# A change to a kernel

A Trainium2 kernel in Tile. Each change is traced through the code before it is run; then its result is given, and at the end why.

## The inputs

From the reference program:

~~~python
kernel_name = 'mk_gnn_resnorm_d1_gnn_r8_db2771'
_drawn_inputs = setup_inputs
def setup_inputs(seed: int=0):
    np.random.seed(seed)
    _w = jnp.asarray
    def _rec_inputs():
        import jax
        import jax.numpy as jnp
        _gk = jax.random.key(seed)
        x = -0.000202 + 1 * jax.random.normal(jax.random.fold_in(_gk, 1), (6250, 128), jnp.float32)
        _s = jax.random.randint(jax.random.fold_in(_gk, 2), (100000,), 0, 6250, jnp.int32)
        _d = jax.random.randint(jax.random.fold_in(_gk, 3), (100000,), 0, 6250, jnp.int32)
        _loop = jnp.arange(6250, dtype=jnp.int32)
        src = jnp.concatenate([_s, _d, _loop])
        dst = jnp.concatenate([_d, _s, _loop])
        _o = jnp.argsort(dst, stable=True)
        src = src[_o]
        dst = dst[_o]
        edge_attr_128 = -6.47781e-05 + 0.999943 * jax.random.normal(jax.random.fold_in(_gk, 11), (206250, 128), jnp.float32)
        return (x, src, dst, edge_attr_128)
    x, src, dst, edge_attr_128 = _rec_inputs()
    def _L0_gnn_setup():
        import jax, jax.numpy as jnp
        import numpy as np
        N_NODES = 6250
        N_EDGES = 200000
        DIM_H = 128
        N_HEADS = 8
        OUT_DIM = DIM_H // N_HEADS
        key = jax.random.key(seed)
        ks = jax.random.split(key, 7)
        scale = 1.0 / np.sqrt(DIM_H)
        return {'h': jax.random.normal(ks[0], (N_NODES, DIM_H), dtype=jnp.float32), 'edge_attr': jax.random.normal(ks[1], (N_EDGES, DIM_H), dtype=jnp.float32), 'WQ': jax.random.normal(ks[2], (DIM_H, DIM_H), dtype=jnp.float32) * scale, 'WK': jax.random.normal(ks[3], (DIM_H, DIM_H), dtype=jnp.float32) * scale, 'WV': jax.random.normal(ks[4], (DIM_H, DIM_H), dtype=jnp.float32) * scale, 'WE': jax.random.normal(ks[5], (DIM_H, DIM_H), dtype=jnp.float32) * scale, 'edge_index': jax.random.randint(ks[6], (2, N_EDGES), 0, N_NODES, dtype=jnp.int64)}
    _L0_gnn_all = _L0_gnn_setup()
    _L0_gnn_in = {k: v for k, v in _L0_gnn_all.items() if k in ('WQ', 'WK', 'WV', 'WE')}
    del _L0_gnn_all
    return {'x': x, 'src': src, 'dst': dst, 'edge_attr_128': edge_attr_128, 'L0_gnn_WQ': _L0_gnn_in['WQ'], 'L0_gnn_WK': _L0_gnn_in['WK'], 'L0_gnn_WV': _L0_gnn_in['WV'], 'L0_gnn_WE': _L0_gnn_in['WE']}
def setup_inputs(seed=0):
    import zlib
    import numpy as np
    out = dict(_drawn_inputs(seed))
    spreads = {}
    factors = {}
    for name, (base, spread) in spreads.items():
        noise = np.random.default_rng([zlib.crc32(name.encode()), seed]).standard_normal(out[name].shape)
        drawn = base * np.exp(spread * noise) if base else spread * noise
        out[name] = jnp.asarray(drawn.astype(out[name].dtype))
    for name, factor in factors.items():
        out[name] = (out[name] * factor).astype(out[name].dtype)
    return out
~~~

## The kernel

This version passes the check below. Parts that the changes do not touch are left out, as marked.

~~~python
from contextlib import ExitStack
import concourse.bass as bass
import concourse.tile as tile
from concourse import mybir
from concourse.bass import ds
from concourse._compat import with_exitstack
F32 = mybir.dt.float32
I32 = mybir.dt.int32
BF16 = mybir.dt.bfloat16
U8 = mybir.dt.uint8
AF = mybir.ActivationFunctionType
ALU = mybir.AluOpType
AX = mybir.AxisListType
P = 128
N, E, D, H, DH = 6250, 206250, 128, 8, 16
NT = (E + P - 1) // P
EPAD = NT * P
B = 4
G = 4
HW = 64
QUAD = 4
STEPS = 16
DRIFT = 24
MW = D + H
CH = 8
GB = 11
XB = 12
LOCK = XB + 6
STEP = 3
GLEAD = 2
OHB = 5
TAIL = 8
LAST = NT - TAIL
QL = N // P
HEAD = 132
NG = (NT + G - 1) // G
AHEAD = 2
EB = 5
SLAG = 2
WT = 8
RC = 16
NJ = (NT + WT - 1) // WT
QW = 42
QP = 3
QROWS = QP * QW
QLOOK = 3
QREG = 16
COL0 = 24
COLP = (7, 3)
COLA = (8, 11)
COLV = (8, 5)
COLL = 8
RING = 4096
SUMS = 12
XT_AT = RING + P
NB = (N + P - 1) // P
def cut_batches():
    out, t = [], 0
    while t < NT:
        k = B
        if t >= NT - TAIL:
            k = 2 if NT - t > 3 else 1
        out.append(range(t, t + k))
        t += k
    return out
def column_tiles():
    last = LAST // B - 1
    n = (last - 2 - COL0 + COLL) * COLP[1] // COLP[0]
    return [B * min(COL0 + k * COLP[0] // COLP[1], last - (n - 1 - k)) + B - 1 for k in range(n)]
def window_of(t):
    return (t // (QUAD * G), STEPS * (t // G % QUAD)) if t < LAST else (NT, HW)
def first_node(k):
    return (QUAD * k * G * N + NT // 2) // NT - DRIFT
def window_start(t):
    k, at = window_of(t)
    return (QL * P if k == NT else first_node(k)) + at
def q_built(j):
    return min(NB, (j * N // NJ + 3 * P - 1) // P)
@with_exitstack
def edge_attention(ctx: ExitStack, tc: tile.TileContext, x, xT, srcT, srcC, dstT, dstB, dst0, bnd, lo, eaT,
                   wq, wkv, we, out, kv, qtab, qs, relD):
    nc = tc.nc
    cp = ctx.enter_context(tc.tile_pool(name="const", bufs=1))
    spread = cp.tile([P, 2 * N + 2], F32, name="xT_sb")
    xT_sb = spread[:, 1:2 * N + 1].rearrange("p (n z) -> p n z", z=2)[:, :, 0]
    C0 = min(NT, HEAD)
    src_sb = [cp.tile([P, C0], I32, name="src0"), cp.tile([P, max(1, NT - C0)], I32, name="src1")]
    nc.sync.dma_start(src_sb[0], srcT[:, :C0])
    wkv_sb = cp.tile([D, 2 * D], F32, name="wkv_sb")
    nc.scalar.dma_start(wkv_sb, wkv)
    NX = 12
# ... lines 92 to 94 left out
    wq_sb = cp.tile([D, D], F32, name="wq_sb")
    we_sb = cp.tile([D, D], F32, name="we_sb")
    nc.scalar.dma_start(we_sb, we)
    nc.scalar.dma_start(wq_sb, wq)
    dst_sb = cp.tile([P, NT], I32, name="dst_sb")
    rel = dst_sb.bitcast(F32)
    ones = cp.tile([P, 1], F32, name="ones")
    nc.vector.memset(ones, 1.0)
    iota_f = cp.tile([P, P], F32, name="iota_f")
    shift = cp.tile([P, 3 * P], F32, name="shift")
    ident = cp.tile([P, P], F32, name="ident")
    onehots = [cp.tile([P, HW + 2 * B * P], F32, name=f"onehot{i}") for i in range(OHB)]
    cnt_i = cp.tile([1, 1], I32, name="cnt_i")
    batches = cut_batches()
    nbat = len(batches)
    col_batches = [t // B for t in column_tiles()]
    col_half = (len(col_batches) + 1) // 2
    col_at = cp.tile([col_half, 2, P], I32, name="col_at")
    def src_col(t):
        return src_sb[0][:, t:t + 1] if t < C0 else src_sb[1][:, t - C0:t - C0 + 1]
    with ExitStack() as fast:
        ip = fast.enter_context(tc.tile_pool(name="init", bufs=1))
        nc.scalar.dma_start(dst_sb[:, :C0], dstT[:, :C0])
        lo_sb = ip.tile([P, NG], I32, name="lo_sb")
        nc.scalar.dma_start(lo_sb, lo)
        io_i = ip.tile([P, 3 * P], I32, name="io_i")
        nc.gpsimd.iota(io_i, pattern=[[1, 3 * P]], base=-P, channel_multiplier=-1)
        io2 = ip.tile([P, P], I32, name="io2")
# ... lines 123 to 129 left out
        dB_sb = [ip.tile([P, WT * P], I32, name="dB_sb", bufs=1)]
        nc.scalar.dma_start(dB_sb[0][:min(P, NJ)], dstB[:min(P, NJ)])
        bnd_c = ip.tile([P, (NJ + P - 1) // P], I32, name="bnd_c")
        nc.scalar.dma_start(bnd_c, bnd[1:].rearrange("o (g p) -> p (o g)", p=P))
        starts = ip.tile([1, NJ], I32, name="starts")
        nc.scalar.dma_start(starts, dst0)
        bnd_r = ip.tile([1, NJ], I32, name="bnd_r")
# ... lines 137 to 139 left out
        third = ip.tile([P, 1], I32, name="third")
        nc.gpsimd.iota(third, pattern=[[0, 1]], base=0, channel_multiplier=21846)
        nc.vector.tensor_scalar(third, third, 16, None, op0=ALU.arith_shift_right)
        node = ip.tile([P, 1], F32, name="node")
        nc.vector.tensor_copy(node, third)
        cn = ip.tile([P, 16], F32, name="cn")
        nc.vector.memset(cn, 0.0)
        counts = []
        def count(rows, cl, vals, hi):
            nc.vector.tensor_scalar(cl, vals, 0.0, float(hi), op0=ALU.max, op1=ALU.min)
            nc.vector.tensor_tensor(cl, cl, vals, op=ALU.is_equal)
            nc.vector.tensor_reduce(cn[:rows, len(counts):len(counts) + 1], cl, axis=AX.X, op=ALU.add)
            counts.append(rows)
        def from_window(i):
            a, k = i * P, min(P, NJ - i * P)
            if i == len(dB_sb):
                dB_sb.append(ip.tile([P, WT * P], I32, name="dB_sb", bufs=1))
                nc.sync.dma_start(dB_sb[i][:k], dstB[a:a + k])
            d = dB_sb[i]
            w = ip.tile([P, 1], F32, name="wq0", bufs=2)
            nc.vector.tensor_tensor(w[:k], d[:k, :1], bnd_c[:k, i:i + 1], op=ALU.min)
            r = ip.tile([P, WT * P], BF16, name="relq", bufs=1)
            nc.vector.tensor_scalar(r[:k], d[:k], w[:k], None, op0=ALU.subtract)
            nc.sync.dma_start(relD[a:a + k], r[:k])
            cl = wp.tile([P, WT * P], F32, name="clq", tag="kvst", bufs=2)
# ... lines 165 to 181 left out
        def late_loads():
            if NT > C0:
                nc.sync.dma_start(src_sb[1], srcT[:, C0:])
                nc.sync.dma_start(dst_sb[:, C0:], dstT[:, C0:])
        def count_inside():
            W = 4 * 2 * D
            for a in range(0, NT, W):
                e = min(NT, a + W)
                cl = wp.tile([P, W], F32, name="cl", tag="kvst", bufs=2)[:, :e - a]
                count(P, cl, rel[:, a:e], HW - 1)
            nc.vector.tensor_reduce(cn[:, :1], cn, axis=AX.X, op=ALU.add)
            pc = psT.tile([1, 1], F32, name="pc", tag="oT")
            nc.tensor.matmul(pc, cn[:, :1], ones, start=True, stop=True)
            nc.vector.tensor_copy(cnt_i, pc)
        gp = fast.enter_context(tc.tile_pool(name="gather", bufs=GB))
        ep = fast.enter_context(tc.tile_pool(name="edges", bufs=EB))
        wp = fast.enter_context(tc.tile_pool(name="work", bufs=3))
        sp = fast.enter_context(tc.tile_pool(name="sums", bufs=7))
        psE = fast.enter_context(tc.tile_pool(name="psE", bufs=1, space=bass.MemoryType.PSUM))
        psQ = fast.enter_context(tc.tile_pool(name="psQ", bufs=1, space=bass.MemoryType.PSUM))
        psT = fast.enter_context(tc.tile_pool(name="psT", bufs=2, space=bass.MemoryType.PSUM))
        psA = fast.enter_context(tc.tile_pool(name="psA", bufs=2, space=bass.MemoryType.PSUM))
        psX = fast.enter_context(tc.tile_pool(name="psX", bufs=1, space=bass.MemoryType.PSUM))
        iota_p = psX.tile([P, HW], F32, name="iota_p")
        exp_p = psX.tile([P, B, H], F32, name="exp_p")
        nc.vector.tensor_copy(iota_p, iota_f[:, :HW])
        def pair_bank(i, name, shape):
            pool, tag = ((psE, "eps"), (psT, "oT"), (psQ, "qps"), (psT, "oT"))[i % 4]
            return pool.tile(shape, F32, name=name, tag=tag)
        KB = 4
        def table(b0):
            st = wp.tile([P, KB, 2 * D], F32, name="kvst", bufs=2)
            blocks = range(b0, min(NB, b0 + KB))
            for b in blocks:
                n = min(P, N - b * P)
                ps = pair_bank(b, "kvacc", [P, 2 * D])
                made = nc.tensor.matmul(ps[:n], xT_sb[:, b * P:b * P + n], wkv_sb,
                                        start=True, stop=True)
                if b % 2:
                    nc.vector.tensor_copy(st[:n, b - b0, :], ps[:n])
                else:
                    nc.scalar.copy(st[:n, b - b0, :], ps[:n])
            full = [b for b in blocks if (b + 1) * P <= N]
            if full:
                nc.sync.dma_start(
                    kv[b0 * P:(b0 + len(full)) * P].rearrange("(b p) f -> p b f", p=P),
                    st[:, :len(full), :])
            if len(full) < len(blocks):
                b = blocks[-1]
                nc.sync.dma_start(kv[b * P:N], st[:N - b * P, b - b0, :])
            return made
        manual = []
        xbs, stores, norms, pending, ready, finished, loaded_x = {}, [], [], [], [], [], set()
        built, qwork, loaded, regs, rels = [], [], {}, [], {}
        def q_rows(q):
            n = min(P, N - q * P)
            ps = psT.tile([P, D], F32, name="qrows", tag="oT")
            nc.tensor.matmul(ps[:n], xT_sb[:, q * P:q * P + n], wq_sb, start=True, stop=True)
            yield ps
            st = wp.tile([P, QP, D], BF16, name="qst", bufs=2)
            r1 = wp.tile([P, D], F32, name="qr1", bufs=2)
            yield nc.vector.tensor_copy(st[:n, 0, :], ps[:n])
            yield nc.vector.tensor_tensor(r1[:n], ps[:n], st[:n, 0, :], op=ALU.subtract)
            yield nc.vector.tensor_copy(st[:n, 1, :], r1[:n])
            yield nc.vector.tensor_tensor(st[:n, 2, :], r1[:n], st[:n, 1, :], op=ALU.subtract)
            nc.sync.dma_start(qs[q * P * QP:(q * P + n) * QP].rearrange("(p s) f -> p s f", s=QP), st[:n])
            built.append(q)
        def build_q(until, now):
            while qwork or (now and len(built) < until):
                if not qwork:
                    qwork.append(q_rows(len(built)))
                if next(qwork[0], None) is None:
                    qwork.pop()
                if not now:
                    break
        def load_q(j):
            if j >= NJ or j in loaded:
                return
            if j % QREG == 0:
                regs[:] = nc.values_load_multi_w_load_instructions(
                    starts[0:1, j:min(NJ, j + QREG)], engines=(mybir.EngineType.SP,),
                    min_val=0, max_val=(N - QW) * QP,
                    skip_runtime_bounds_check_because="starts are bounded by bnd")[1]
            loaded[j] = wp.tile([QROWS, D], BF16, name="qw", bufs=QLOOK + 2)
            nc.sync.dma_start(loaded[j], qs[ds(regs[j % QREG], QROWS), :])
        def load_rel(c):
            if c in rels or c * RC >= NT:
                return
            n = min(RC, NT - c * RC) * P
            rels[c] = wp.tile([QROWS, RC * P], BF16, name="relb", bufs=2)
            nc.sync.dma_start(rels[c][:, :n], relD.rearrange("j e -> (j e)")[None, c * RC * P:c * RC * P + n]
                              .to_broadcast([QROWS, n]))
        chunks, aggs, sums, st8, expanded = {}, {}, {}, {}, {}
        def load_chunk(c):
            if c in chunks or c * CH >= NT:
                return
            n = min(CH, NT - c * CH) * P
            tl = ep.tile([P, CH * P], F32, name="ea")
            nc.sync.dma_start(tl[:, :n], eaT[:, c * CH * P:c * CH * P + n])
            chunks[c] = tl
        def ea_tiles(t, n):
            load_chunk(t // CH)
            j = t % CH * P
            return chunks[t // CH][:, j:j + n * P]
        def lag(b):
            return max(STEP, 12 - (b - LOCK) // 40)
        col_tiles, xT_bytes = {}, spread.bitcast(U8)
        used = [0]
        copied, projected = {}, []
        def columns(eng, b, share=1.0):
            size, runs = COLA if eng is nc.scalar else COLV
            first = 0 if eng is nc.scalar else COLA[0] * COLA[1]
            engine = mybir.EngineType.Activation if eng is nc.scalar else mybir.EngineType.DVE
            copy = eng.copy if eng is nc.scalar else eng.tensor_copy
            due = int((b - COL0 + COLL - 1 + share) * runs * COLP[1] / COLP[0] + 1e-6)
            while copied.get(engine, 0) < min(due, len(col_batches) * runs):
                k, j = divmod(copied.get(engine, 0), runs)
                copied[engine] = copied.get(engine, 0) + 1
                if k not in col_tiles:
                    col_tiles[k] = wp.tile([P, P], F32, name="xcol", bufs=4)
                to, j = col_tiles[k].bitcast(U8), first + j * size
                at = nc.values_load_multi_w_load_instructions(
                    col_at[k % col_half:k % col_half + 1, k // col_half, j:j + size], engines=(engine,),
                    min_val=XT_AT, max_val=XT_AT + 8 * (N - 1) + 4,
                    skip_runtime_bounds_check_because="edges name nodes")[1]
                if eng is nc.vector:
                    for c in range(0, size, 2):
                        both = [xT_bytes[:, ds(a - XT_AT, 8)] for a in at[c:c + 2]]
                        eng.tensor_tensor(to[:, 4 * (j + c):4 * (j + c) + 8], *both, op=ALU.bitwise_or)
                    continue
                for c in range(size):
                    copy(to[:, 4 * (j + c):4 * (j + c) + 4], xT_bytes[:, ds(at[c] - XT_AT, 4)])
        def project_columns(b):
            if b not in col_batches:
                return
            g = gathered[b]
            k = col_batches.index(b)
            pk = psT.tile([P, 2 * D], F32, name="colkv", tag="oT")
            nc.tensor.matmul(pk, col_tiles.pop(k), wkv_sb, start=True, stop=True)
            projected.append((g, pk))
        def place_columns():
            while projected:
                g, pk = projected.pop()
                nc.scalar.copy(g[:, B - 1, :], pk)
        def gather(b, made=None):
            rows, f = (x, D) if b < XB else (kv, 2 * D)
            g = gp.tile([P, B, 2 * D], F32, name="kvrows")
            for i, t in enumerate(batches[b]):
                if b in col_batches and i == B - 1:
                    continue
                k = min(P, (E - t * P + 63) // 64 * 64)
                if k < P:
                    nc.vector.memset(g[k:, i, :], 0.0)
                ins = nc.gpsimd.indirect_dma_start(
                    out=g[:k, i, :f], out_offset=None, in_=rows,
                    in_offset=bass.IndirectOffsetOnAxis(ap=src_col(t)[:k], axis=0))
                if i == 0 and b >= LOCK:
                    made = expanded[b - lag(b)]
                if i == 0 and made is not None:
                    tc.add_manual_dep(ins.ins, made.ins.name,
                                      mybir.DependencyInfo(mybir.DependencyClass.Sync, mybir.DependencyReason.DATA),
                                      reason="gathers keep to TensorE's pace")
            return g
        def project(g, n):
            pt = psT.tile([P, B, P], F32, name="xtps", tag="oT")
            for i in range(n):
                nc.tensor.transpose(pt[:, i, :], g[:, i, :D], ident)
            xgT = wp.tile([P, B, P], F32, name="xgT", tag="kq", bufs=2)
            nc.scalar.copy(xgT[:, :n], pt[:, :n])
            for i in range(0, n, 2):
                k = min(2, n - i)
                pk = pair_bank(i // 2, "kvps", [P, 2, 2 * D])
                for j in range(k):
                    nc.tensor.matmul(pk[:, j, :], xgT[:, i + j, :], wkv_sb, start=True, stop=True)
                nc.scalar.copy(g[:, i:i + k, :], pk[:, :k, :])
        def together(b):
            t0 = batches[b][0]
            n = len(batches[b])
            if n == B and b + 1 < nbat and len(batches[b + 1]) == B and t0 % (2 * B) == 0:
                return [b, b + 1]
            return [] if n == B and t0 % (2 * B) else [b]
        def stage_0(b):
            group = together(b)
            if not group:
                return
            t0, n = batches[b][0], sum(len(batches[i]) for i in group)
            tl = onehots[used[0] % OHB]
            used[0] += 1
            nc.vector.tensor_tensor(tl[:, HW:].rearrange("p (t n) -> p t n", n=P)[:, :n, :HW],
                                    iota_p[:, None, :].to_broadcast([P, n, HW]),
                                    rel[:, t0:t0 + n, None].to_broadcast([P, n, HW]), op=ALU.is_equal)
            for i in group:
                st8[i] = tl, HW + (batches[i][0] - t0) * P - window_of(batches[i][0])[1], None
        def stage_0t(b):
            group = together(b)
            if not group:
                return
            t0, n = batches[b][0], sum(len(batches[i]) for i in group)
            ohT = wp.tile([QROWS, 2 * B * P], BF16, name="onehotT", bufs=3)
            e0 = t0 % RC * P
            nc.vector.tensor_scalar(ohT[:, :n * P], rels[t0 // RC][:, e0:e0 + n * P], node[:QROWS], None,
                                    op0=ALU.is_equal)
            for i in group:
                tl, at, _ = st8[i]
                k = (batches[i][0] - t0) * P
                st8[i] = (tl, at), ohT[:, k:k + len(batches[i]) * P]
        def stage_a(b, g):
            t0, n = batches[b][0], len(batches[b])
            if b < XB:
                project(g, n)
            oh, ohT = st8.pop(b)
            pq = psQ.tile([P, B, D], F32, name="qps")
            for i in range(n):
                expanded[b] = nc.tensor.matmul(pq[:, i, :], ohT[:, i * P:i * P + P], loaded[t0 // WT],
                                               start=True, stop=True)
            pe = psE.tile([P, B, D], F32, name="eps")
            ea = ea_tiles(t0, n)
            for i in range(n):
                nc.tensor.matmul(pe[:, i, :], ea[:, i * P:i * P + P], we_sb, start=True, stop=True)
            st8[b] = [n, g, oh, pq, pe]
        def stage_b(b):
            n, g, oh, pq, pe = st8[b]
            t0 = wp.tile([P, B, D], F32, name="kq", bufs=2)
            nc.vector.tensor_tensor(t0[:, :n], g[:, :n, :D], pq[:, :n], op=ALU.mult)
            yield
            t1 = wp.tile([P, B, D], F32, name="kqe", bufs=2)
            nc.vector.tensor_tensor(t1[:, :n], t0[:, :n], pe[:, :n], op=ALU.mult)
            yield
            sc = wp.tile([P, B, H], F32, name="sc")
            nc.vector.tensor_reduce(sc[:, :n], t1[:, :n].rearrange("p b (h d) -> p b h d", h=H),
                                    axis=AX.X, op=ALU.add)
            yield
            nc.vector.tensor_scalar(sc[:, :n], sc[:, :n], -20.0, 20.0, op0=ALU.max, op1=ALU.min)
            st8[b] = [n, g, oh, sc]
        def weigh(b):
            n, g, oh, sc = st8[b]
            nc.scalar.activation(exp_p[:, :n], sc[:, :n], AF.Exp, scale=0.25)
            m = wp.tile([P, B, MW], F32, name="msg")
            nc.scalar.activation(m[:, :n, D:], sc[:, :n], AF.Exp, scale=0.25)
            st8[b] = [n, g, oh, m]
        def windows(q):
            return [(k, first_node(k) - q * P) for k in range((LAST - 1) // (QUAD * G) + 1)
                    if -HW - STEPS * (QUAD - 1) < first_node(k) - q * P < P]
        def add_windows(ps, q, first, stop):
            parts = windows(q)
            for i, (k, s) in enumerate(parts):
                nc.tensor.matmul(ps, shift[:, P - s:2 * P - s], sums[k],
                                 start=first and i == 0, stop=stop and i == len(parts) - 1)
        def finish(j):
            q = 2 * j
            ps = psT.tile([P, 2, MW], F32, name="finps", tag="oT")
            for i in range(2):
                add_windows(ps[:, i], q + i, True, True)
            fin = sp.tile([P, 2, MW], F32, name="fin", bufs=2)
            nc.scalar.copy(fin, ps)
            pending.append(layernorm(nc, sp, fin, xbs.pop(q), out, q, 2, stores))
        def messages(b):
            n, g, oh, m = st8[b]
            nc.vector.tensor_tensor(
                m[:, :n, :D].rearrange("p b (h d) -> p b h d", h=H),
                g[:, :n, D:].rearrange("p b (h d) -> p b h d", h=H),
                exp_p[:, :n, :, None].to_broadcast([P, n, H, DH]), op=ALU.mult)
        def stage_c(b):
            n, g, oh, m = st8.pop(b)
            for i in range(n):
                t = batches[b][i]
                k, _ = window_of(t)
                q = t * N // NT // P
                if q % 2 == 0 and q < NB and q not in loaded_x:
                    loaded_x.add(q)
                    xbs[q] = load_x(nc, sp, x, q, min(2, NB - q))
                final = k == NT
                if k not in aggs:
                    aggs[k] = psA.tile([P, 1, MW], F32, name="agg")
                    if final:
                        add_windows(aggs[k][:, 0], QL, True, False)
                tail = t == NT - 1 or window_of(t + 1)[0] != k
                nc.tensor.matmul(aggs[k][:, 0], oh[0][:, oh[1] + i * P:oh[1] + i * P + P], m[:, i, :],
                                 start=not final and t % (QUAD * G) == 0, stop=tail)
                if tail and final:
                    norms.extend(pending)
                    pending.clear()
                    while norms:
                        fill()
                    norms.append(layernorm(nc, sp, aggs.pop(k), xbs.pop(QL), out, QL, 1, stores))
                elif tail:
                    sums[k] = sp.tile([P, MW], F32, name="sum", bufs=SUMS)
                    nc.scalar.copy(sums[k], aggs.pop(k)[:, 0])
                    while len(finished) < QL // 2 and all(v <= k for v, _ in windows(2 * len(finished) + 1)):
                        ready.append(len(finished))
                        finished.append(k)
        gathered = {b: gather(b) for b in range(2)}
        for b0 in range(0, NB, KB):
            made = table(b0)
            if b0 == 2 * KB:
                load_chunk(0)
            for b in range(len(gathered), min(XB, nbat)):
                if (b - 2 if b < 5 else b) * KB > b0:
                    break
                gathered[b] = gather(b, made=made)
        assert len(gathered) == min(XB, nbat)
        from_window(0)
        build_q(q_built(QLOOK + 2), True)
        nc.sync.dma_start(col_at, srcC.rearrange("(h p) e -> p h e", h=2))
        nc.vector.tensor_scalar(col_at, col_at, 8, XT_AT + 4, op0=ALU.mult, op1=ALU.add)
        second = col_at[:, :, COLA[0] * COLA[1]:].rearrange("p h (c s) -> p h c s", s=2)[:, :, :, 1]
        nc.vector.tensor_scalar(second, second, 4, None, op0=ALU.subtract)
        load_rel(0)
        for j in range(QLOOK):
            load_q(j)
        def fill():
            if qwork:
                build_q(0, False)
            elif norms and next(norms[0], None) is None:
                norms.pop(0)
        held = []
        for b in range(nbat + 3):
            if b >= XB and not manual:
                manual.append(fast.enter_context(tc.manual_schedule()))
            held += [(b + SLAG, store) for store in stores]
            stores.clear()
            if held and (held[0][0] <= b or b >= nbat):
                held.pop(0)[1]()
            if b < nbat:
                load_chunk(batches[b][0] // CH + EB - 3)
                load_rel(batches[b][0] // RC + 1)
                load_q(batches[b][0] // WT + QLOOK)
                g = gathered.pop(b)
                if b == min(XB, nbat - 1):
                    late_loads()
                if b == min(XB + 8, nbat - 1):
                    relative(C0, NT)
                if b == 14:
                    from_window(1)
                if b == 0:
                    for i in range(AHEAD):
                        stage_0(i)
                        stage_0t(i)
                stage_a(b, g)
                if b + GLEAD < nbat and b + GLEAD not in gathered:
                    gathered[b + GLEAD] = gather(b + GLEAD)
                columns(nc.scalar, b, 0.5)
            norms.extend(pending)
            pending.clear()
            for j in ready:
                finish(j)
            ready.clear()
            steps = stage_b(b - 1) if 0 <= b - 1 < nbat else iter(())
            next(steps, None)
            if b + AHEAD < nbat:
                stage_0(b + AHEAD)
            fill()
            next(steps, None)
            if b + AHEAD < nbat:
                stage_0t(b + AHEAD)
            fill()
            next(steps, None)
            if 0 <= b - 2 < nbat:
                messages(b - 2)
            if b < nbat:
                columns(nc.vector, b)
            fill()
            next(steps, None)
            fill()
            place_columns()
            if 0 <= b - 1 < nbat:
                weigh(b - 1)
            if b < nbat:
                columns(nc.scalar, b)
            if 0 <= b - 2 < nbat:
                stage_c(b - 2)
            if b < nbat:
                project_columns(b + GLEAD)
                build_q(q_built(min(NJ - 1, batches[b][0] // WT + QLOOK + 2)), True)
                if not qwork and len(built) < q_built(
                        min(NJ - 1, batches[min(nbat - 1, b + 3)][0] // WT + QLOOK + 2)):
                    qwork.append(q_rows(len(built)))
                    next(qwork[0])
            if b == min(60, nbat):
                count_inside()
            if b == min(80, nbat + 1):
                inside = nc.values_load(cnt_i[0:1, 0:1], min_val=0, max_val=2 * EPAD,
                                        skip_runtime_bounds_check_because="two counts of EPAD edges")
        while norms:
            fill()
        for store in [f for _, f in held] + stores:
            store()
    with tc.If(inside != 2 * E):
        any_order(tc, x, xT_sb, srcT, dstT, eaT, wq_sb, we_sb, iota_f, out, kv, qtab)
@with_exitstack
def any_order(ctx, tc, x, xT_sb, srcT, dstT, eaT, wq_sb, we_sb, iota_f, out, kv, qtab):
    nc = tc.nc
    ap = ctx.enter_context(tc.tile_pool(name="any", bufs=1))
    lp = ctx.enter_context(tc.tile_pool(name="anyl", bufs=2))
    ps1 = ctx.enter_context(tc.tile_pool(name="anyps", bufs=2, space=bass.MemoryType.PSUM))
    for b in range(NB):
        n = min(P, N - b * P)
        ps = ps1.tile([P, D], F32, name="qtps")
        nc.tensor.matmul(ps[:n], xT_sb[:, b * P:b * P + n], wq_sb, start=True, stop=True)
        st = lp.tile([P, D], F32, name="qts")
        nc.scalar.copy(st[:n], ps[:n])
        nc.sync.dma_start(qtab[b * P:b * P + n], st[:n])
    acc = ap.tile([P, NB, MW], F32, name="acc")
    nc.vector.memset(acc, 0.0)
    with tc.For_i(0, NT, 1) as t:
        ea = lp.tile([P, P], F32, name="aea")
        nc.sync.dma_start(ea, eaT[:, ds(t * P, P)])
        si = lp.tile([P, 1], I32, name="asi")
        nc.sync.dma_start(si, srcT[:, ds(t, 1)])
        di = lp.tile([P, 1], I32, name="adi")
        nc.sync.dma_start(di, dstT[:, ds(t, 1)])
        df = lp.tile([P, 1], F32, name="adf")
        nc.vector.tensor_copy(df, di)
        qi = lp.tile([P, 1], I32, name="aqi")
        nc.vector.tensor_scalar(qi, df, 0.0, None, op0=ALU.max)
        g = lp.tile([P, 2 * D], F32, name="ag")
        nc.gpsimd.indirect_dma_start(out=g[:], out_offset=None, in_=kv,
                                     in_offset=bass.IndirectOffsetOnAxis(ap=si[:, 0:1], axis=0))
        gq = lp.tile([P, D], F32, name="agq")
        nc.gpsimd.indirect_dma_start(out=gq[:], out_offset=None, in_=qtab,
                                     in_offset=bass.IndirectOffsetOnAxis(ap=qi[:, 0:1], axis=0))
        pe = ps1.tile([P, D], F32, name="aeps")
        nc.tensor.matmul(pe, ea, we_sb, start=True, stop=True)
        nc.vector.tensor_tensor(gq, gq, g[:, :D], op=ALU.mult)
        nc.vector.tensor_tensor(gq, gq, pe, op=ALU.mult)
        sc = lp.tile([P, H], F32, name="asc")
        nc.vector.tensor_reduce(sc, gq.rearrange("p (h d) -> p h d", h=H), axis=AX.X, op=ALU.add)
        nc.vector.tensor_scalar(sc, sc, -20.0, 20.0, op0=ALU.max, op1=ALU.min)
        m = lp.tile([P, MW], F32, name="amsg")
# ... lines 611 to 614 left out
        dq = lp.tile([P, NB], F32, name="adq")
        nc.vector.tensor_scalar(dq, iota_f[:, :NB], -float(P), df, op0=ALU.mult, op1=ALU.add)
        oh = lp.tile([P, NB, P], F32, name="aoh", bufs=1)
        nc.vector.tensor_tensor(oh, iota_f[:, None, :].to_broadcast([P, NB, P]),
                                dq[:, :, None].to_broadcast([P, NB, P]), op=ALU.is_equal)
        for b0 in range(0, NB, 3):
            k = min(3, NB - b0)
            pa = ps1.tile([P, 3, MW], F32, name="aagg")
# ... lines 623 to 626 left out
        stores = []
# ... lines 628 to 630 left out
def load_x(nc, sp, x, q, k):
    n = min(P, N - q * P)
    xb = sp.tile([P, k, D], F32, name="xb", bufs=2)
    nc.sync.dma_start(xb[:n], x[q * P:q * P + (k - 1) * P + n].rearrange("(b p) f -> p b f", p=n))
    return xb
def layernorm(nc, sp, agg, xb, out, q, k, stores):
    n = min(P, N - q * P)
    def new(name, *w):
        return sp.tile([P, k, *w], F32, name=name, bufs=2)
    rz, h, st, mv, v, y, vh, w = (new(*a) for a in (
        ("rz", H), ("h", D), ("st", 6), ("mv", 2), ("v", 1), ("y", 1), ("vh", 1), ("w", 1)))
    vec = nc.vector
    yield vec.tensor_scalar(rz[:n], agg[:n, :, D:], 1e-6, None, op0=ALU.add)
    yield vec.reciprocal(rz[:n], rz[:n])
    yield vec.tensor_tensor(h[:n].rearrange("p b (h d) -> p b h d", h=H),
                            agg[:n, :, :D].rearrange("p b (h d) -> p b h d", h=H),
                            rz[:n, :, :, None].to_broadcast([n, k, H, DH]), op=ALU.mult)
    yield vec.tensor_tensor(h[:n], h[:n], xb[:n], op=ALU.add)
    for i in range(k):
        yield vec.bn_stats(st[:n, i], h[:n, i])
    for i in range(k):
        yield vec.bn_aggr(mv[:n, i], st[:n, i])
    yield vec.tensor_scalar(v[:n], mv[:n, :, 1:2], 1e-5, None, op0=ALU.add)
    yield vec.tensor_scalar(y[:n].bitcast(I32), v[:n].bitcast(I32), -0.5, float(0x5F3759DF),
                            op0=ALU.mult, op1=ALU.add)
    yield vec.tensor_scalar(vh[:n], v[:n], -0.5, None, op0=ALU.mult)
    for _ in range(3):
        yield vec.tensor_tensor(w[:n], y[:n], y[:n], op=ALU.mult)
        yield vec.tensor_tensor(w[:n], w[:n], vh[:n], op=ALU.mult)
        yield vec.scalar_tensor_tensor(y[:n], w[:n], 1.5, y[:n], op0=ALU.add, op1=ALU.mult)
    for i in range(k):
        yield vec.tensor_scalar(h[:n, i], h[:n, i], mv[:n, i, 0:1], y[:n, i], op0=ALU.subtract, op1=ALU.mult)
    stores.append(lambda: nc.sync.dma_start(
        out[q * P:q * P + (k - 1) * P + n].rearrange("(b p) f -> p b f", p=n), h[:n]))
def kernel(x, src, dst, edge_attr_128, L0_gnn_WQ, L0_gnn_WK, L0_gnn_WV, L0_gnn_WE):
# ... lines 666 to 669 left out
    src, dst, ea = np.asarray(src), np.asarray(dst), np.asarray(edge_attr_128)
# ... lines 671 to 697 left out
    args = {k: nc.dram_tensor(k, a.shape, mybir.dt.from_np(a.dtype), kind="ExternalInput").ap()
            for k, a in arrays.items()}
    args["out"] = nc.dram_tensor("out", (N, D), F32, kind="ExternalOutput").ap()
    args["kv"] = nc.dram_tensor("kv", (N, 2 * D), F32, kind="Internal").ap()
    args["qs"] = nc.dram_tensor("qs", (N * QP, D), BF16, kind="Internal").ap()
    args["relD"] = nc.dram_tensor("relD", (NJ, WT * P), BF16, kind="Internal").ap()
    args["qtab"] = nc.dram_tensor("qtab", (N, D), F32, kind="Internal").ap()
# ... lines 705 to 709 left out
~~~

## The check

Each version is built for the chip and then run in the instruction-level simulator with its race detector on. The run must end, and the outputs must be finite and agree with the reference within bounds. A version can fail by a data race, a semaphore race, a deadlock, NaN or inf, wrong values, a read of memory that it has not written, or a refusal by the build. The simulator fills memory that was never written with NaN and refuses most reads of bytes that still belong to an earlier tile. Tile gives a tile its slot at its first write; tiles of one tag take their slots in the order in which the code first writes them, while other ready work may be reordered; a deadlock over slots is found when the kernel is built. The race detector takes semaphore waits and drains, with what follows from them, as order. Queue order serves between TensorE's matmuls and transposes, except in the row-tile case below; on another engine it does not order a compute instruction's write after an earlier compute instruction's read, whatever the distance. It also counts as data races, when nothing orders them, two engines on one PSUM bank and 32-partition quadrant, reads included; two matmuls from different row tiles of one tiling mode into one bank and quadrant; and two Pool instructions in which different Q7 cores both read or both write the same 16 partitions, the cores being counted from each operand's start partition. A wait on an engine's compute instruction covers its earlier compute instructions. Most reads of SBUF or PSUM bytes last written under another tensor's name are refused, padding included.

## Change 1, to the kernel above

~~~diff
--- before.py
+++ after.py
@@ -23,11 +23,10 @@
 DRIFT = 24
 MW = D + H
 CH = 8
-GB = 11
+GB = 10
 XB = 12
-LOCK = XB + 6
-STEP = 3
-GLEAD = 2
+LOCK = XB + 4
+STEP = 1
 OHB = 5
 TAIL = 8
 LAST = NT - TAIL
@@ -46,10 +45,8 @@
 QLOOK = 3
 QREG = 16
 COL0 = 24
-COLP = (7, 3)
-COLA = (8, 11)
-COLV = (8, 5)
-COLL = 8
+COLP = 4
+COLV = 8
 RING = 4096
 SUMS = 12
 XT_AT = RING + P
@@ -64,9 +61,7 @@
         t += k
     return out
 def column_tiles():
-    last = LAST // B - 1
-    n = (last - 2 - COL0 + COLL) * COLP[1] // COLP[0]
-    return [B * min(COL0 + k * COLP[0] // COLP[1], last - (n - 1 - k)) + B - 1 for k in range(n)]
+    return [B * b + B - 1 for b in range(COL0, LAST // B, COLP)]
 def window_of(t):
     return (t // (QUAD * G), STEPS * (t // G % QUAD)) if t < LAST else (NT, HW)
 def first_node(k):
@@ -200,13 +195,16 @@
         psE = fast.enter_context(tc.tile_pool(name="psE", bufs=1, space=bass.MemoryType.PSUM))
         psQ = fast.enter_context(tc.tile_pool(name="psQ", bufs=1, space=bass.MemoryType.PSUM))
         psT = fast.enter_context(tc.tile_pool(name="psT", bufs=2, space=bass.MemoryType.PSUM))
-        psA = fast.enter_context(tc.tile_pool(name="psA", bufs=2, space=bass.MemoryType.PSUM))
+        psA = fast.enter_context(tc.tile_pool(name="psA", bufs=1, space=bass.MemoryType.PSUM))
+        psP = fast.enter_context(tc.tile_pool(name="psP", bufs=2, space=bass.MemoryType.PSUM))
         psX = fast.enter_context(tc.tile_pool(name="psX", bufs=1, space=bass.MemoryType.PSUM))
-        iota_p = psX.tile([P, HW], F32, name="iota_p")
-        exp_p = psX.tile([P, B, H], F32, name="exp_p")
+        bank = psX.tile([P, HW + B * H], F32, name="bank")
+        iota_p = bank[:, :HW]
+        exp_p = bank[:, HW:].rearrange("p (b h) -> p b h", h=H)
         nc.vector.tensor_copy(iota_p, iota_f[:, :HW])
+        agg = psA.tile([P, 2, MW], F32, name="agg")
         def pair_bank(i, name, shape):
-            pool, tag = ((psE, "eps"), (psT, "oT"), (psQ, "qps"), (psT, "oT"))[i % 4]
+            pool, tag = ((psE, "eps"), (psP, "pps"), (psQ, "qps"), (psP, "pps"))[i % 4]
             return pool.tile(shape, F32, name=name, tag=tag)
         KB = 4
         def table(b0):
@@ -240,9 +238,9 @@
             yield ps
             st = wp.tile([P, QP, D], BF16, name="qst", bufs=2)
             r1 = wp.tile([P, D], F32, name="qr1", bufs=2)
-            yield nc.vector.tensor_copy(st[:n, 0, :], ps[:n])
+            yield nc.scalar.copy(st[:n, 0, :], ps[:n])
             yield nc.vector.tensor_tensor(r1[:n], ps[:n], st[:n, 0, :], op=ALU.subtract)
-            yield nc.vector.tensor_copy(st[:n, 1, :], r1[:n])
+            yield nc.scalar.copy(st[:n, 1, :], r1[:n])
             yield nc.vector.tensor_tensor(st[:n, 2, :], r1[:n], st[:n, 1, :], op=ALU.subtract)
             nc.sync.dma_start(qs[q * P * QP:(q * P + n) * QP].rearrange("(p s) f -> p s f", s=QP), st[:n])
             built.append(q)
@@ -271,7 +269,7 @@
             rels[c] = wp.tile([QROWS, RC * P], BF16, name="relb", bufs=2)
             nc.sync.dma_start(rels[c][:, :n], relD.rearrange("j e -> (j e)")[None, c * RC * P:c * RC * P + n]
                               .to_broadcast([QROWS, n]))
-        chunks, aggs, sums, st8, expanded = {}, {}, {}, {}, {}
+        chunks, sums, st8, expanded = {}, {}, {}, {}
         def load_chunk(c):
             if c in chunks or c * CH >= NT:
                 return
@@ -284,37 +282,29 @@
             j = t % CH * P
             return chunks[t // CH][:, j:j + n * P]
         def lag(b):
-            return max(STEP, 12 - (b - LOCK) // 40)
+            return max(STEP, 12 - (b - LOCK) // 4)
         col_tiles, xT_bytes = {}, spread.bitcast(U8)
         used = [0]
-        copied, projected = {}, []
-        def columns(eng, b, share=1.0):
-            size, runs = COLA if eng is nc.scalar else COLV
-            first = 0 if eng is nc.scalar else COLA[0] * COLA[1]
-            engine = mybir.EngineType.Activation if eng is nc.scalar else mybir.EngineType.DVE
-            copy = eng.copy if eng is nc.scalar else eng.tensor_copy
-            due = int((b - COL0 + COLL - 1 + share) * runs * COLP[1] / COLP[0] + 1e-6)
-            while copied.get(engine, 0) < min(due, len(col_batches) * runs):
-                k, j = divmod(copied.get(engine, 0), runs)
-                copied[engine] = copied.get(engine, 0) + 1
-                if k not in col_tiles:
-                    col_tiles[k] = wp.tile([P, P], F32, name="xcol", bufs=4)
-                to, j = col_tiles[k].bitcast(U8), first + j * size
+        projected = []
+        def columns(b, part):
+            k, c = divmod(b - (COL0 - COLP - 1), COLP)
+            if not 0 <= k < len(col_batches):
+                return
+            if k not in col_tiles:
+                col_tiles[k] = wp.tile([P, P], F32, name="xcol", bufs=2)
+            to = col_tiles[k].bitcast(U8)
+            half = P // COLP // 2
+            for j in range((2 * c + part) * half, (2 * c + part + 1) * half, COLV):
                 at = nc.values_load_multi_w_load_instructions(
-                    col_at[k % col_half:k % col_half + 1, k // col_half, j:j + size], engines=(engine,),
-                    min_val=XT_AT, max_val=XT_AT + 8 * (N - 1) + 4,
+                    col_at[k % col_half:k % col_half + 1, k // col_half, j:j + COLV],
+                    engines=(mybir.EngineType.DVE,), min_val=XT_AT, max_val=XT_AT + 8 * (N - 1) + 4,
                     skip_runtime_bounds_check_because="edges name nodes")[1]
-                if eng is nc.vector:
-                    for c in range(0, size, 2):
-                        both = [xT_bytes[:, ds(a - XT_AT, 8)] for a in at[c:c + 2]]
-                        eng.tensor_tensor(to[:, 4 * (j + c):4 * (j + c) + 8], *both, op=ALU.bitwise_or)
-                    continue
-                for c in range(size):
-                    copy(to[:, 4 * (j + c):4 * (j + c) + 4], xT_bytes[:, ds(at[c] - XT_AT, 4)])
-        def project_columns(b):
+                for i in range(0, COLV, 2):
+                    both = [xT_bytes[:, ds(a - XT_AT, 8)] for a in at[i:i + 2]]
+                    nc.vector.tensor_tensor(to[:, 4 * (j + i):4 * (j + i) + 8], *both, op=ALU.bitwise_or)
+        def project_columns(b, g):
             if b not in col_batches:
                 return
-            g = gathered[b]
             k = col_batches.index(b)
             pk = psT.tile([P, 2 * D], F32, name="colkv", tag="oT")
             nc.tensor.matmul(pk, col_tiles.pop(k), wkv_sb, start=True, stop=True)
@@ -355,11 +345,10 @@
                     nc.tensor.matmul(pk[:, j, :], xgT[:, i + j, :], wkv_sb, start=True, stop=True)
                 nc.scalar.copy(g[:, i:i + k, :], pk[:, :k, :])
         def together(b):
-            t0 = batches[b][0]
-            n = len(batches[b])
-            if n == B and b + 1 < nbat and len(batches[b + 1]) == B and t0 % (2 * B) == 0:
-                return [b, b + 1]
-            return [] if n == B and t0 % (2 * B) else [b]
+            first = LAST // B
+            if (b - first if b >= first else b) % 2:
+                return []
+            return [i for i in (b, b + 1) if i < nbat and (i < first) == (b < first)]
         def stage_0(b):
             group = together(b)
             if not group:
@@ -390,27 +379,33 @@
             if b < XB:
                 project(g, n)
             oh, ohT = st8.pop(b)
-            pq = psQ.tile([P, B, D], F32, name="qps")
+            pq = psQ.tile([P, B * P], F32, name="qps")
+            expanded[b] = nc.tensor.matmul(pq[:, :n * P], loaded[t0 // WT], ohT, start=True, stop=True)
+            qT = wp.tile([P, B * P], F32, name="qT", bufs=2)
+            nc.scalar.copy(qT[:, :n * P], pq[:, :n * P])
+            pe = psE.tile([P, B * P], F32, name="eps")
+            nc.tensor.matmul(pe[:, :n * P], we_sb, ea_tiles(t0, n), start=True, stop=True)
+            st8[b] = [n, g, oh, pe, qT]
+        def pairs(b):
+            n, g, oh, pe, qT = st8[b]
+            eq = wp.tile([P, B * P], F32, name="eq", bufs=2)
+            nc.vector.tensor_tensor(eq[:, :n * P], qT[:, :n * P], pe[:, :n * P], op=ALU.mult)
+            st8[b] = [n, g, oh, eq]
+        def turn(b):
+            n, g, oh, eq = st8[b]
+            pp = psP.tile([P, B, D], F32, name="pps")
             for i in range(n):
-                expanded[b] = nc.tensor.matmul(pq[:, i, :], ohT[:, i * P:i * P + P], loaded[t0 // WT],
-                                               start=True, stop=True)
-            pe = psE.tile([P, B, D], F32, name="eps")
-            ea = ea_tiles(t0, n)
-            for i in range(n):
-                nc.tensor.matmul(pe[:, i, :], ea[:, i * P:i * P + P], we_sb, start=True, stop=True)
-            st8[b] = [n, g, oh, pq, pe]
+                nc.tensor.transpose(pp[:, i, :], eq[:, i * P:i * P + P], ident)
+            st8[b] = [n, g, oh, pp]
         def stage_b(b):
-            n, g, oh, pq, pe = st8[b]
-            t0 = wp.tile([P, B, D], F32, name="kq", bufs=2)
-            nc.vector.tensor_tensor(t0[:, :n], g[:, :n, :D], pq[:, :n], op=ALU.mult)
-            yield
-            t1 = wp.tile([P, B, D], F32, name="kqe", bufs=2)
-            nc.vector.tensor_tensor(t1[:, :n], t0[:, :n], pe[:, :n], op=ALU.mult)
-            yield
+            n, g, oh, pp = st8[b]
+            t1 = wp.tile([P, B, D], F32, name="kq", bufs=2)
+            nc.vector.tensor_tensor(t1[:, :n], g[:, :n, :D], pp[:, :n], op=ALU.mult)
+            fill()
             sc = wp.tile([P, B, H], F32, name="sc")
             nc.vector.tensor_reduce(sc[:, :n], t1[:, :n].rearrange("p b (h d) -> p b h d", h=H),
                                     axis=AX.X, op=ALU.add)
-            yield
+            fill()
             nc.vector.tensor_scalar(sc[:, :n], sc[:, :n], -20.0, 20.0, op0=ALU.max, op1=ALU.min)
             st8[b] = [n, g, oh, sc]
         def weigh(b):
@@ -451,22 +446,21 @@
                     loaded_x.add(q)
                     xbs[q] = load_x(nc, sp, x, q, min(2, NB - q))
                 final = k == NT
-                if k not in aggs:
-                    aggs[k] = psA.tile([P, 1, MW], F32, name="agg")
-                    if final:
-                        add_windows(aggs[k][:, 0], QL, True, False)
+                u = (LAST - 1) // (QUAD * G) + 1 if final else k
+                if final and t == LAST:
+                    add_windows(agg[:, u % 2], QL, True, False)
                 tail = t == NT - 1 or window_of(t + 1)[0] != k
-                nc.tensor.matmul(aggs[k][:, 0], oh[0][:, oh[1] + i * P:oh[1] + i * P + P], m[:, i, :],
+                nc.tensor.matmul(agg[:, u % 2], oh[0][:, oh[1] + i * P:oh[1] + i * P + P], m[:, i, :],
                                  start=not final and t % (QUAD * G) == 0, stop=tail)
                 if tail and final:
                     norms.extend(pending)
                     pending.clear()
                     while norms:
                         fill()
-                    norms.append(layernorm(nc, sp, aggs.pop(k), xbs.pop(QL), out, QL, 1, stores))
+                    norms.append(layernorm(nc, sp, agg[:, u % 2:u % 2 + 1], xbs.pop(QL), out, QL, 1, stores))
                 elif tail:
                     sums[k] = sp.tile([P, MW], F32, name="sum", bufs=SUMS)
-                    nc.scalar.copy(sums[k], aggs.pop(k)[:, 0])
+                    nc.scalar.copy(sums[k], agg[:, k % 2])
                     while len(finished) < QL // 2 and all(v <= k for v, _ in windows(2 * len(finished) + 1)):
                         ready.append(len(finished))
                         finished.append(k)
@@ -484,7 +478,7 @@
         build_q(q_built(QLOOK + 2), True)
         nc.sync.dma_start(col_at, srcC.rearrange("(h p) e -> p h e", h=2))
         nc.vector.tensor_scalar(col_at, col_at, 8, XT_AT + 4, op0=ALU.mult, op1=ALU.add)
-        second = col_at[:, :, COLA[0] * COLA[1]:].rearrange("p h (c s) -> p h c s", s=2)[:, :, :, 1]
+        second = col_at.rearrange("p h (c s) -> p h c s", s=2)[:, :, :, 1]
         nc.vector.tensor_scalar(second, second, 4, None, op0=ALU.subtract)
         load_rel(0)
         for j in range(QLOOK):
@@ -495,7 +489,7 @@
             elif norms and next(norms[0], None) is None:
                 norms.pop(0)
         held = []
-        for b in range(nbat + 3):
+        for b in range(nbat + 4):
             if b >= XB and not manual:
                 manual.append(fast.enter_context(tc.manual_schedule()))
             held += [(b + SLAG, store) for store in stores]
@@ -506,7 +500,7 @@
                 load_chunk(batches[b][0] // CH + EB - 3)
                 load_rel(batches[b][0] // RC + 1)
                 load_q(batches[b][0] // WT + QLOOK)
-                g = gathered.pop(b)
+                g = gathered.pop(b) if b in gathered else gather(b)
                 if b == min(XB, nbat - 1):
                     late_loads()
                 if b == min(XB + 8, nbat - 1):
@@ -517,41 +511,37 @@
                     for i in range(AHEAD):
                         stage_0(i)
                         stage_0t(i)
+                if b > 0:
+                    turn(b - 1)
                 stage_a(b, g)
-                if b + GLEAD < nbat and b + GLEAD not in gathered:
-                    gathered[b + GLEAD] = gather(b + GLEAD)
-                columns(nc.scalar, b, 0.5)
+            elif b == nbat:
+                turn(b - 1)
+            place_columns()
             norms.extend(pending)
             pending.clear()
             for j in ready:
                 finish(j)
             ready.clear()
-            steps = stage_b(b - 1) if 0 <= b - 1 < nbat else iter(())
-            next(steps, None)
+            columns(b, 0)
+            if 0 <= b - 2 < nbat:
+                stage_b(b - 2)
+            if 0 <= b - 3 < nbat:
+                messages(b - 3)
+            fill()
             if b + AHEAD < nbat:
                 stage_0(b + AHEAD)
+                fill()
+                stage_0t(b + AHEAD)
+            columns(b, 1)
+            if b < nbat:
+                pairs(b)
+            if 0 <= b - 2 < nbat:
+                weigh(b - 2)
+            if 0 <= b - 3 < nbat:
+                stage_c(b - 3)
             fill()
-            next(steps, None)
-            if b + AHEAD < nbat:
-                stage_0t(b + AHEAD)
-            fill()
-            next(steps, None)
-            if 0 <= b - 2 < nbat:
-                messages(b - 2)
             if b < nbat:
-                columns(nc.vector, b)
-            fill()
-            next(steps, None)
-            fill()
-            place_columns()
-            if 0 <= b - 1 < nbat:
-                weigh(b - 1)
-            if b < nbat:
-                columns(nc.scalar, b)
-            if 0 <= b - 2 < nbat:
-                stage_c(b - 2)
-            if b < nbat:
-                project_columns(b + GLEAD)
+                project_columns(b, g)
                 build_q(q_built(min(NJ - 1, batches[b][0] // WT + QLOOK + 2)), True)
                 if not qwork and len(built) < q_built(
                         min(NJ - 1, batches[min(nbat - 1, b + 3)][0] // WT + QLOOK + 2)):
~~~

### Trace

1. Diff, in order.
 - Constants: GB 11→10, LOCK 16, STEP 1, GLEAD gone, COLP=4, COLV=8.
 - `column_tiles` takes every fourth batch.
 - PSUM pools: psA 1, new psP 2, psX one tile `bank`; `agg` is one tile; `pair_bank` uses "pps".
 - `q_rows`: two casts move to ScalarE.
 - `lag` falls faster; `columns` runs on VectorE only.
 - `project_columns` takes g; `together` regroups.
 - `stage_a` makes transposed q and e; new `pairs` and `turn`; `stage_b` is a plain function.
 - `stage_c` uses halves of `agg`.
 - `second` covers all columns; the loop is one stage longer; gathers come at iteration b.

2. PSUM space: psE 1, psQ 1, psT 2, psA 1, psP 2, psX 1 make 8 banks. `bank` is 96 fp32 and `agg` 272 fp32, each within 512. SBUF: g −4096, kqe −4096, xcol −1024, qT and eq +8192, so 1024 bytes less. Space fits.

3. Shapes. `matmul(pq[:, :n * P], loaded[t0 // WT], ohT)`: stationary 126×128 bf16, moving 126×512 bf16, output 128×512 fp32, exactly one bank; it gives q transposed. `pe` uses we_sb 128×128 against ea 128×512, which gives e transposed. `pairs` reads SBUF qT and PSUM pe, one PSUM input only. `turn` transposes fp32 128×128 blocks into fp32 pp, so pp is edges×D, matching `g[:, :n, :D]`. The product k·q·e is the former one in another order, with rounding differences only.

4. Batches: NT=1612, LAST=1604, so b=0..400 hold 4 tiles, then 2,2,2,1,1, nbat=406. `together`: even b<400 pairs; b=400 gives [400]; 401 gives [401,402]; 403 gives [403,404]; 405 gives [405]. In `stage_0t`, t0=1604 has t0%16=4 with 4 tiles; 1608 has 8 with 3; 1611 has 11 with 1: none leaves its rels chunk. For 402 the offset is 64+256−64=256, so the slice 256:384 is tile 1's upper half, then tile 2's 64 written columns. The padding's zeroing is in left-out lines, which the change leaves alone. onehotT: at b=399 groups 398, 400, 401 exist, three slots, and 398's last reader `stage_a(399)` is already issued.

5. Pipeline. At iteration b: turn(b−1), stage_a(b), stage_b(b−2), messages(b−3), pairs(b), weigh(b−2), stage_c(b−3). pairs(b−1) precedes turn(b−1); turn(b−2) was in b−1; messages(b−3) reads exp_p before weigh(b−2) overwrites it. The drain: turn(405) at 406, stage_b at 407, stage_c at 408; `range(nbat + 4)` reaches 409. st8's tuples have 5, 4, 4, 4 entries, as unpacked.

6. Do iota_p and exp_p in one bank collide? VectorE reads iota_p in `stage_0` while ScalarE writes exp_p in `weigh`. Both are slices of the one tile `bank`, and Tile serializes two engines on one bank within a tensor. The same covers `agg`: `nc.scalar.copy(sums[k], agg[:, k % 2])` against the next window's matmul.

7. Does the next window's start=True destroy the other half? The Trainium skill's PSUM page says first_mm clears bits over the bank, not data. Window k is complete at its tail before k+1 starts, so no open group loses its bits. Final: u=(1603)//16+1=101, half 1; window 100 used half 0. `add_windows` at t==LAST starts it, and the rest accumulate. No two groups are open together.

8. psP slots in the first 12 batches: does `project` deadlock? Writes run T(b−2), Pj(b−1), T(b−1), Pj(b). Pj(b) needs T(b−2) freed, which is `stage_b(b-2)`, later in the code. Its t1 needs a "kq" slot, shared with xgT. At b=2: xgT(2) takes xgT(0)'s slot, and t1(0) takes xgT(1)'s, freed when Pj(1) ends. Pj(1) used Pj(0)'s bank. Later, t1(b−2) takes t1(b−3)'s slot or xgT(b−1)'s. So stage_b(b−2) waits for nothing of Pj(b), and this phase is not under manual order; there is no cycle. From b=12 project is gone: T(b−1) needs T(b−3), consumed in iteration b−1.

9. Gathers. Twelve are coded before the loop with ten slots: gather(10) waits for stage_c(0) at iteration 3, gather(11) for stage_c(1); neither stage needs them, and stage_a(10) comes later. From 12 on, gather(b) takes g(b−10), freed at iteration b−7. `expanded[b - lag(b)]`: b=16 gives 4; b=60 and later gives b−1, already set when the gather is issued. Rows are first read at b+2.

10. Columns: batches 24, 28,…,400, 95 of them, col_half 48. `divmod(b-19, 4)`: k=0 at b=19..22, each 2×16 entries, all 128 columns; projected at 24; k=94 at 395..398, projected at 400. xcol: k=2 starts at 27 after k=0's read at 24, so two slots suffice. Even entry 8n+4 yields [value, gap], odd 8n yields [gap, value]; OR joins them. Bounds: 8·6249+12 = 50004 of 50008 bytes. `place_columns` writes g at b+1, ahead of stage_b at b+2. The host array srcC is in the left-out `kernel`; its row count rests on unseen lines.

11. oT's two slots under manual order. colkv is held from the end of b to `place_columns` in b+1, before `finish`. One q_rows may hold the other. Does `count_inside` at b=60 need a third, since 60=24+36 is a column batch? If q_rows were held there, pc would block TensorE before stage_a(61), whose qT copy precedes `place_columns` on ScalarE: a deadlock. At b=60, `build_q(..., True)` empties qwork; q_built(35)=(1082+383)//128=11. The prefetch asks for q_built(36)=(1113+383)//128=11, and built is already 11, so nothing starts. pc gets the free slot.

12. Remaining: q_rows' ScalarE copies read PSUM (`ps`) and SBUF (`r1`) and write bf16 to SBUF, legal. qT, eq, sc and msg are read within a slot's life. Five fills per iteration over some 16 iterations exceed a norm's 22 steps. `late_loads` at 12 and `relative` at 20 precede tile 132 (stage_0 at b=30, gather at 33). any_order and from_window are partly left out; no printed use of a removed name remains.

13. No fault found. The riskiest new access is the shared bank of iota_p and exp_p, closed by `bank = psX.tile([P, HW + B * H], F32, name="bank")`, one tensor that Tile tracks by bank; next is oT at b=60, closed by 11 against 11. The forecast is a pass.

Verdict before the run: it passes the check (chance of passing: 82 in 100).

### Result

The version passed the check.

## Why change 1 passed

A near version deadlocked:

~~~text
DeadlockException: Deadlock detected!
Tile pc_7059 (needed by I-7060, InstMatmult from kernel.py::189) is waiting for a slot of tag 'oT' of pool 'psT' (bufs=1); all of that tag's slots are held by colkv_7048.
If the tiles on a line above must be live at the same time, raise bufs= for their tag or give some of them another tag.
  line 695, in kernel: with tile.TileContext(nc) as tc:
~~~

From that version to this one:

~~~diff
--- before.py
+++ after.py
@@ -195,10 +195,11 @@
         psE = fast.enter_context(tc.tile_pool(name="psE", bufs=1, space=bass.MemoryType.PSUM))
         psQ = fast.enter_context(tc.tile_pool(name="psQ", bufs=1, space=bass.MemoryType.PSUM))
-        psT = fast.enter_context(tc.tile_pool(name="psT", bufs=1, space=bass.MemoryType.PSUM))
+        psT = fast.enter_context(tc.tile_pool(name="psT", bufs=2, space=bass.MemoryType.PSUM))
         psA = fast.enter_context(tc.tile_pool(name="psA", bufs=1, space=bass.MemoryType.PSUM))
         psP = fast.enter_context(tc.tile_pool(name="psP", bufs=2, space=bass.MemoryType.PSUM))
         psX = fast.enter_context(tc.tile_pool(name="psX", bufs=1, space=bass.MemoryType.PSUM))
-        iota_p = psX.tile([P, HW], F32, name="iota_p")
-        exp_p = psX.tile([P, B, H], F32, name="exp_p")
+        bank = psX.tile([P, HW + B * H], F32, name="bank")
+        iota_p = bank[:, :HW]
+        exp_p = bank[:, HW:].rearrange("p (b h) -> p b h", h=H)
         nc.vector.tensor_copy(iota_p, iota_f[:, :HW])
         agg = psA.tile([P, 2, MW], F32, name="agg")
@@ -345,9 +346,8 @@
                 nc.scalar.copy(g[:, i:i + k, :], pk[:, :k, :])
         def together(b):
-            t0 = batches[b][0]
-            n = len(batches[b])
-            if n == B and b + 1 < nbat and len(batches[b + 1]) == B and t0 % (2 * B) == 0:
-                return [b, b + 1]
-            return [] if n == B and t0 % (2 * B) else [b]
+            first = LAST // B
+            if (b - first if b >= first else b) % 2:
+                return []
+            return [i for i in (b, b + 1) if i < nbat and (i < first) == (b < first)]
         def stage_0(b):
             group = together(b)
~~~

The tightest spot is tag `oT` at b=60. Batch 60 is a column batch (24+36). `project_columns` therefore writes `colkv` there, and its reader, the copy in `place_columns`, is issued only in iteration 61, after `stage_a`. Between the two, `count_inside` writes `pc` under the same tag.

The near version's message says exactly this: `pc_7059` waits for `oT` (bufs=1), held by `colkv_7048`. The loop likely closes under `manual_schedule`. On TensorE the matmul of `pc` stands before `stage_a(61)`. On ScalarE the copy into `qT`, which needs `stage_a(61)`'s matmul, stands before the copy that frees `colkv`.

Here `psT` has `bufs=2`. The other slot is free at that moment: `build_q(..., True)` empties `qwork`, and q_built(35)=q_built(36)=11, so the prefetch starts no new `qrows`.

The second slot is paid for by `bank = psX.tile(...)`. Two tiles under two tags cost two PSUM banks. One tile of 96 fp32 costs one, and the total stays eight: psE 1, psQ 1, psT 2, psA 1, psP 2, psX 1. The near version reached eight with psT 1 and psX 2.

The rule on tags and slots comes from Tile and the message; the eight banks come from the Trainium skill's PSUM page.

On a chip. No chip run of this version is shown, and a pass in the simulator leaves that open.

The trace in hindsight. Step 11 decided it: it found `pc`, `colkv` and `qrows` on one tag at b=60 and recounted both q_built values to 11. Step 2 gives the eight banks that allow two slots. Step 13 ranked this spot second, behind the shared bank.

Step 9 is false in "gather(10) waits for stage_c(0)" and "gather(11) for stage_c(1)". `stage_c` reads only `oh` and `m`; the last reader of g is `messages`, so the waits are for messages(0) and messages(1). The iterations and the conclusion stand.

The pass settles the open doubt on the rows of srcC in the left-out `kernel` (step 10), for these inputs.

To carry over. When a change under a manual schedule makes a PSUM tile live into the next iteration, list every other writer of its tag issued in between, one-off helpers included, and count them against `bufs` at that very iteration.
